# A change to a kernel

A Trainium2 kernel in raw Bass. Each change is traced through the code before it is run; then its result is given, and at the end why.

## The inputs

From the reference program:

~~~python
kernel_name = 'mk_perceiver_d1_seqx_r4_1cd5a0'
~~~

The reference program's inputs, by name, type and shape:

~~~text
x: float32 [4, 64, 256]
ctx_512: float32 [4, 1024, 128]
L0_xattn_Wq: float32 [256, 1024]
L0_xattn_Wk: float32 [128, 1024]
L0_xattn_Wv: float32 [128, 1024]
L0_xattn_Wo: float32 [1024, 256]
L0_xattn_bo: float32 [256]
L0_attn_k: float32 [2048, 256]
L0_attn_v: float32 [2048, 256]
L0_ffn_router_w: float32 [8, 256]
L0_ffn_w1: float32 [8, 256, 1024]
L0_ffn_b1: float32 [8, 1024]
L0_ffn_w2: float32 [8, 1024, 256]
L0_ffn_b2: float32 [8, 256]
~~~

## The kernel

This version passes the check below. Parts that the changes do not touch are left out, as marked.

~~~python
from contextlib import ExitStack
import concourse.bass as bass
from concourse import mybir
F32 = mybir.dt.float32
I32 = mybir.dt.int32
F16 = mybir.dt.float16
ALU = mybir.AluOpType
ACT = mybir.ActivationFunctionType
AX = mybir.AxisListType
P = 128
BANK = 512
EPS = 1e-5
PSCALE = 256.0
WSCALE = 256.0
PARTS = ((0, 0), (0, 1), (1, 0))
def perceiver_kernel(nc, x, ctx_in, wq, wk, wv, wo, bo, bank_k, bank_v, router_w, w1, b1, w2, b2, out):
    B, SEQ, D = x.shape
    KEYS, CD = ctx_in.shape[1:]
    INNER = wq.shape[1]
    HD = 64
    H = INNER // HD
    NBANK = bank_k.shape[0]
    E, _, HID = w1.shape
    CAP = int(SEQ * 2.0 / E) + 1
    TOK = B * SEQ
    NJ = TOK // P
    DC = D // P
    KC = KEYS // P
    MC = INNER // P
    NB = NBANK // P
    HC = HID // P
    TPB = H * SEQ // P
    TILES = B * TPB
    GT = 4
    GROUPS = TILES // GT
    SLOTS = 2 * CAP
    AS = NJ * SLOTS
    RING = 4
    with ExitStack() as stack:
        def sb(name, shape, dt=F32):
            return stack.enter_context(nc.sbuf_tensor(name, shape, dt))
        def sem(name):
            return stack.enter_context(nc.semaphore(name))
# ... lines 44 to 65 left out
        rwT = sb("rwT", [P, DC, E])
        b1_sb = sb("b1_sb", [E * HC, P])
        b1T = sb("b1T", [P, E * HC])
        earlier = sb("earlier", [P, SEQ])
        later = sb("later", [P, SEQ])
        slot_no = sb("slot_no", [P, NJ, AS])
        count17 = sb("count17", [P, CAP], I32)
        bn6 = sb("bn6", [P, NJ, 6])
        mv = sb("mv", [P, NJ, 2])
        vare = sb("vare", [P, NJ])
        rstd = sb("rstd", [P, NJ])
        mhalf = sb("mhalf", [P, 1])
        nmax = sb("nmax", [P, TILES])
        den = sb("den", [P, TILES])
        rden = sb("rden", [P, TILES])
        ssq = sb("ssq", [P, NJ])
        msq = sb("msq", [P, NJ])
        rnorm = sb("rnorm", [P, NJ])
        lmax = sb("lmax", [P, NJ])
        lexp = sb("lexp", [P, NJ, E])
        lsum = sb("lsum", [P, NJ])
        lrec = sb("lrec", [P, NJ])
        prob = sb("prob", [P, NJ, E])
        rank_ge = sb("rank_ge", [P, NJ, E])
        rank_gt = sb("rank_gt", [P, NJ, E])
# ... lines 91 to 97 left out
        aT = region_w[:, :].rearrange("p (m t) -> p m t", m=MC)
        rb = wk_sb[:, 0:BANK]
        def halves(region, n=None):
            return region.bitcast(F16).rearrange("p (w n) -> p w n", w=2)
        qt = halves(region_q[:, :]).rearrange("p w (b h s) -> p w b h s", b=B, h=H)
        ctx_sb = halves(region_c[:, :]).rearrange("p w (b c d) -> p w b c d", b=B, c=KC)
        ctxT = halves(region_x[:, :]).rearrange("p w (n k) -> p w n k", n=2)
        w1_split = halves(region_a[:, :]).rearrange("p w (n c h) -> p w n c h", n=2, c=DC)
        probs = region_p[:, :].rearrange("p (n k) -> p n k", n=3)
        b2_bc = region_p[0:AS, 0:E * D].rearrange("p (e d) -> p e d", e=E)
        pT = halves(region_t[:, :]).rearrange("p w (n c q) -> p w n c q", n=2, c=KC)
        act_bank = region_q[:, :].rearrange("p (j n) -> p j n", j=NJ)
        actT = region_t[:, 4096:8192].rearrange("p (j i t) -> p j i t", j=NJ, i=NB)
        k_sb = region_1[:, :].rearrange("p (i d) -> p i d", i=NB)
        kT = halves(region_k[:, :]).rearrange("p w (c n) -> p w c n", c=DC)
        squares = region_x[:, :]
        xT_split = halves(wk_sb[:, BANK:BANK + DC * TOK]).rearrange("p w (c t) -> p w c t", c=DC)
# ... lines 115 to 118 left out
        def carve(n):
            nonlocal at
            at += n
            return region_k[:, at - n:at]
        own = carve(NJ * E * SLOTS // 2).bitcast(F16).rearrange("p (j e s) -> p j e s", j=NJ, e=E)
        xgT = halves(carve(DC * E * AS)).rearrange("p w (c e s) -> p w c e s", c=DC, e=E)
# ... lines 125 to 135 left out
        ps = stack.enter_context(nc.psum_tensor("ps", [P, 2, 4 * BANK], F32))
        def bank(r, n, width=BANK):
            return ps[:, r, n * BANK:n * BANK + width]
        def score_ps(g):
            return ps[:, 0, (g % 2) * KEYS:(g % 2 + 1) * KEYS]
# ... lines 141 to 163 left out
        gather_dve = sem("gather_dve")
# ... lines 165 to 187 left out
        bank_ps = sem("bank_ps")
# ... lines 189 to 200 left out
        prob_ok = sem("prob_ok")
        spread_ps = sem("spread_ps")
        own_ok = sem("own_ok")
        gather_ps = sem("gather_ps")
        gather_act = sem("gather_act")
        hid_ps = sem("hid_ps")
        hid_in = sem("hid_in")
# ... lines 208 to 217 left out
        SETUP = 2
        extras = {TPB * b + 3: ("ctx", b + 1) for b in range(B - 1)}
        extras.update({TILES - 7 + q: ("k", q) for q in range(4)})
        STEPS = TILES + 2
# ... lines 222 to 226 left out
            if g in extras:
                pair_at[extras[g]] = pairs
                pairs += 1
        def place(h):
            m, r = divmod(h, 2)
            return 2 * (4 * (m // 4) + 2 * (m // 2 % 2) + r) + m % 2
        def even(kind, n):
            return SETUP + 2 * pair_at[kind, n]
        def odd(kind, n):
            return even(kind, n) + 1
        MISC_ORDER = [("r", 0), ("r", 1), ("r", 2), ("r", 3), ("r", 4), ("v", 0), ("v", 1), ("r", 5), ("r", 6), ("r", 7)]
        misc_no = {key: n for n, key in enumerate(MISC_ORDER)}
        block = stack.enter_context(nc.Block())
        @block.sync
        def _(sp):
            def expert(e):
                n = e % RING
                if e < RING:
                    if n == 1:
                        sp.wait_ge(turned, odd("k", 3) + 1)
                    if n == 2:
                        sp.wait_ge(pv_ps, GROUPS)
                    if n == 3:
                        sp.wait_ge(actT_ps, 4 * NJ)
                else:
                    sp.wait_ge(w1_lo, 2 * (e - RING + 1))
                sp.dma_start(w1_sb[n], w1[e].rearrange("(c p) n -> p c n", p=P)).then_inc(w1_in[n], 16)
                if e >= RING:
                    sp.wait_ge(w2_lo, e - RING + 1)
                sp.dma_start(w2_sb[n], w2[e].rearrange("(m p) d -> p m d", p=P)).then_inc(w2_in[n], 16)
            sp.dma_start(x_sb[:, :, :], x.rearrange("(j b) s d -> (b s) j d", j=NJ)).then_inc(x_in, 16)
            wq_v = wq.rearrange("(c p) n -> p c n", p=P)
            sp.dma_start(wq_sb[:, :, 0:BANK], wq_v[:, :, 0:BANK]).then_inc(wq_in[0], 16)
            sp.dma_start(wk_sb[:, :], wk).then_inc(wk_in, 16)
            ctx_v = ctx_in.rearrange("b (p c) d -> b p c d", c=KC)
            sp.dma_start(ctx_in32[:, 0], ctx_v[0]).then_inc(ctx_ld[0], 16)
            sp.dma_start(rw_sb[:, :], router_w).then_inc(rw_in, 16)
            sp.dma_start(b1_sb[:, :], b1.rearrange("e (m p) -> (e m) p", p=P)).then_inc(b1_in, 16)
            sp.dma_start(wq_sb[:, :, BANK:INNER], wq_v[:, :, BANK:INNER]).then_inc(wq_in[1], 16)
            sp.dma_start(bo_bc[:, :], bo.rearrange("(a d) -> a d", a=1).to_broadcast([P, D])).then_inc(bo_in, 16)
            sp.dma_start(ctx_in32[:, 1], ctx_v[1]).then_inc(ctx_ld[1], 16)
            sp.dma_start(wv_sb[:, :], wv).then_inc(wv_in, 16)
            sp.dma_start(wo_sb[:, :, :], wo.rearrange("(m p) d -> p m d", p=P)).then_inc(wo_in, 16)
            sp.dma_start(k_sb, bank_k.rearrange("(p i) d -> p i d", i=NB)).then_inc(k_in, 16)
            sp.dma_start(v_sb[:, :, :], bank_v.rearrange("(p i) d -> p i d", i=NB)).then_inc(v_in, 16)
            expert(0)
            for b in range(2, B):
                sp.wait_ge(ctx_lo, b - 1)
                sp.wait_ge(turned, 2 if b == 2 else odd("ctx", b - 2) + 1)
                sp.dma_start(ctx_in32[:, b % 2], ctx_v[b]).then_inc(ctx_ld[b], 16)
            expert(1)
            sp.wait_ge(turned, odd("p", TILES - 1) + 1)
            sp.dma_start(b2_bc, b2.rearrange("(a e) d -> a e d", a=1).to_broadcast([AS, E, D])).then_inc(b2_in, 16)
            expert(2)
            for e in range(RING - 1, E):
                expert(e)
            out_v = out.rearrange("(j b) s d -> j (b s) d", j=NJ)
            for j in range(NJ):
                sp.wait_ge(fin_ok, j + 1)
                sp.dma_start(out_v[j], fin[:, j]).then_inc(out_done, 16)
            sp.wait_ge(out_done, 16 * NJ)
        @block.gpsimd
        def _(pool):
            steps = 0
            def link(ins):
                nonlocal steps
                steps += 1
                ins.then_inc(pool_step, 1)
                pool.wait_ge(pool_step, steps)
            def power():
                pool.tensor_tensor(rstd[:, lo:hi], vare[:, lo:hi], mhalf[:, 0:1].to_broadcast([P, hi - lo]),
                                   ALU.pow).then_inc(rstd_ok, 1)
            link(pool.memset(mhalf[:, :], -0.5))
            link(pool.memset(ident[:, :], 0.0))
            pool.affine_select(out=ident[:, :], in_=ident[:, :], compare_op=ALU.not_equal, fill=1.0,
                               base=0, pattern=[[-1, P]], channel_multiplier=1).then_inc(consts, 1)
            lo, hi = 0, NJ
            pool.wait_ge(var_ok, 1)
            power()
            def context_lo(b):
                pool.wait_ge(ctx_hi, b + 1)
                pool.tensor_tensor(ctx_sb[:, 1, b], ctx_in32[:, b % 2], ctx_sb[:, 0, b], ALU.subtract).then_inc(ctx_lo, 1)
            def second_lo(e):
                pool.wait_ge(w2_hi, e + 1)
                pool.tensor_tensor(w2_split[e % 3][:, 1], w2_sb[e % RING], w2_split[e % 3][:, 0],
                                   ALU.subtract).then_inc(w2_lo, 1)
            context_lo(0)
            pool.wait_ge(bo_in, 16)
            pool.wait_ge(x_in, 16)
            for j in range(NJ):
                pool.tensor_tensor(x1[:, j], x_sb[:, j], bo_bc[:, :], ALU.add).then_inc(resid, 1)
            for m, sign in ((earlier, 1), (later, -1)):
                link(pool.memset(m[:, :], 1.0))
                for n in range(P // SEQ):
                    rows = m[n * SEQ:(n + 1) * SEQ, :]
                    link(pool.affine_select(out=rows, in_=rows, compare_op=ALU.is_gt, fill=0.0,
                                            base=0, pattern=[[-sign, SEQ]], channel_multiplier=sign))
            link(pool.iota(count17[:, :], pattern=[[1, CAP]], base=0, channel_multiplier=0))
            link(pool.memset(slot_no[:, :, :], -1.0))
            for j in range(NJ):
                for n in range(2):
                    at_ = j * SLOTS + n * CAP
                    link(pool.tensor_copy(slot_no[64 * n:64 * n + 64, j, at_:at_ + CAP], count17[64 * n:64 * n + 64, :]))
            pool.sem_inc(consts, 1)
            for b in range(1, B):
                context_lo(b)
            n = 1
            for j, kind in ((0, "ln"), (0, "bank"), (1, "ln"), (0, "ln"), (1, "bank"), (1, "ln")):
                lo, hi = j, j + 1
                n += 1
                if kind == "ln":
                    pool.wait_ge(var_ok, n)
                    power()
                else:
                    pool.wait_ge(var_ok, n)
                    pool.tensor_tensor(rnorm[:, lo:hi], msq[:, lo:hi], mhalf[:, 0:1], ALU.pow).then_inc(rstd_ok, 1)
                    if j == NJ - 1:
                        second_lo(0)
                        second_lo(1)
            for e in range(2, E):
                second_lo(e)
        @block.tensor
        def _(pe):
            def free_unit(u):
                if u >= 2:
                    pe.wait_ge(turn_dve, u - 1)
            def turn(u, blocks):
                free_unit(u)
                for dst, src, idn in blocks:
                    mm = pe.transpose(dst, src, idn)
                mm.then_inc(turned, 1)
            def turn_pair(u, sources):
                for half in range(2):
                    turn(u + half, [(bank(1, half)[:, n * P:(n + 1) * P], src, ident[:, :])
                                    for n, src in enumerate(sources[half])])
            def turn_ctx(b, u):
                pe.wait_ge(ctx_ld[b], 16)
                turn_pair(u, [[ctx_in32[:, b % 2, c] for c in range(4 * half, 4 * half + 4)] for half in range(2)])
# ... lines 365 to 372 left out
            for m in range(MC):
                mm = pe.transpose(bank(1, 2 + m // 4)[:, (m % 4) * P:(m % 4 + 1) * P], wk_sb[:, m * P:(m + 1) * P], ident[:, :])
                if m % 4 == 3:
                    mm.then_inc(wkT_ps, 1)
            def queries(m, dst):
                for mm_ in (m, m + 1):
                    for c in range(DC):
                        mm = pe.matmul(dst[:, (mm_ % 2) * TOK:(mm_ % 2 + 1) * TOK], wq_sb[:, c, mm_ * P:(mm_ + 1) * P],
                                       xT[:, c, :], start=(c == 0), stop=(c == DC - 1))
                mm.then_inc(q_ps, 1)
            def query_keys(m, dsts):
                for mm_ in (m, m + 1):
                    for r in range(2):
                        mm = pe.matmul(dsts[r].rearrange("p (b q s) -> p b q s", b=B, q=2)[:, :, mm_ % 2, :],
                                       wkT[64 * r:64 * r + 64, mm_, :], qhT[64 * r:64 * r + 64, mm_, :],
                                       start=True, stop=True)
                        if mm_ % 2:
                            mm.then_inc(qk_ps, 1)
# ... lines 391 to 400 left out
            def scores(g):
                b, t = divmod(g, TPB)
                if t == 0:
                    pe.wait_ge(turn_dve, 2 if b == 0 else odd("ctx", b) + 1)
                if g < TPB:
                    pe.wait_ge(qk_lo, max(g + 1, 4 if g < 2 else 0))
                if g >= 2:
                    pe.wait_ge(exped, g - 1)
# ... lines 409 to 414 left out
            def turn_probs(g):
                pe.wait_ge(exped, g + 1)
                turn_pair(even("p", g), [[probs[:, g % 3, c * P:(c + 1) * P] for c in range(4 * half, 4 * half + 4)]
                                         for half in range(2)])
            def spread_recip(k):
                pe.wait_ge(recip, k + 1)
                n = misc_no["r", k]
                if n:
                    pe.wait_ge(misc_act, n)
                else:
                    pe.wait_ge(small_ok, 1)
                if k == 5:
                    pe.wait_ge(x1_ok, 1)
                if k == 6:
                    pe.wait_ge(x1T_ok, 1)
                for q in range(GT):
                    g = GT * k + q
                    mm = pe.transpose(bank(1, MISC)[:, q * P:(q + 1) * P], rden[:, g:g + 1].to_broadcast([P, P]), ident[:, :])
                mm.then_inc(misc_ps, 1)
            def attend(k, c):
                b = k * GT // TPB
                if c == 0:
                    pe.wait_ge(turn_dve, odd("p", GT * k + GT - 1) + 1)
                    pe.wait_ge(ctx_lo, b + 1)
                    if k:
                        pe.wait_ge(attended, k)
                for cw, pw in PARTS:
                    mm = pe.matmul(bank(1, PV), ctx_sb[:, cw, b, c], pT[:, pw, k % 2, c, :],
                                   start=(c == 0 and cw + pw == 0), stop=(c == KC - 1 and cw == 1))
                if c == KC - 1:
                    mm.then_inc(pv_ps, 1)
            def values(j, half):
                if j == 0 and half == 0:
                    pe.wait_ge(wv_in, 16)
                if half == 0:
                    pe.wait_ge(attended, 4 * j + 4)
                if j == 0:
                    dst = bank(1, MISC)
                    pe.wait_ge(misc_act, misc_no["v", half])
                else:
                    dst = bank(1, half)
                    if half == 0:
                        pe.wait_ge(turn_dve, odd("p", TILES - 1) + 1)
                for m in range(4 * half, 4 * half + 4):
                    for r in range(2):
                        h = 2 * m + r
                        mm = pe.matmul(dst[64 * r:64 * r + 64, (m % 4) * P:(m % 4 + 1) * P], wv_sb[:, h * HD:(h + 1) * HD],
                                       oT[:, place(h), j * P:(j + 1) * P], start=True, stop=True)
                mm.then_inc(misc_ps if j == 0 else vp_ps, 1)
            def project(j):
                pe.wait_ge(wo_in, 16)
                if j == 0:
                    pe.wait_ge(misc_act, misc_no["v", 1] + 1)
                else:
                    pe.wait_ge(vp_out, 2)
                    pe.wait_ge(misc_act, len(MISC_ORDER))
                for m in range(MC):
                    mm = pe.matmul(bank(1, MISC)[:, 0:D], aT[:, m, :], wo_sb[:, m, :], start=(m == 0), stop=(m == MC - 1))
                mm.then_inc(wo_ps, 1)
            def turn_x1(j):
                pe.wait_ge(normed, NJ + j + 1)
                dst = bank(1, MISC)
                if j:
                    pe.wait_ge(x1_ok, 2)
                for c in range(DC):
                    mm = pe.transpose(dst[:, c * P:(c + 1) * P], xn[:, j, c * P:(c + 1) * P], ident[:, :])
                mm.then_inc(x1T_ps, 1)
            def bank_scores(j):
                pe.wait_ge(x1T_ok, j + 1)
                if j == 0:
                    pe.wait_ge(turn_dve, odd("k", 3) + 1)
                    pe.wait_ge(exped, TILES)
                else:
                    pe.wait_ge(attended, GROUPS)
                    pe.wait_ge(vp_out, 2)
                for c in range(DC):
                    for xw, kw in PARTS:
                        for n in range(4):
                            mm = pe.matmul(bank(j, n), xT_split[:, xw, c, j * P:(j + 1) * P],
                                           kT[:, kw, c, n * BANK:(n + 1) * BANK],
                                           start=(c == 0 and xw + kw == 0), stop=(c == DC - 1 and xw == 1))
                mm.then_inc(bank_ps, 1)
            def turn_bank(j):
                pe.wait_ge(gelued, j + 1)
                for u in range(4):
                    for n in range(4):
                        i = 4 * u + n
                        mm = pe.transpose(bank(j, u)[:, n * P:(n + 1) * P], act_bank[:, j, i * P:(i + 1) * P], ident[:, :])
                    mm.then_inc(actT_ps, 1)
            def bank_values(j, half):
                pe.wait_ge(v_in, 16)
                pe.wait_ge(actT_act, 2 * j + 2)
                pe.wait_ge(actT_dve, 2 * j + 2)
                for i in range(half * NB // 2, (half + 1) * NB // 2):
                    mm = pe.matmul(bank(j, 0)[:, 0:D], actT[:, j, i, :], v_sb[:, i, :], start=(i == 0), stop=(i == NB - 1))
                if half:
                    mm.then_inc(bank_out, 1)
            def turn_x2(j):
                pe.wait_ge(normed, 2 * NJ + j + 1)
                for c in range(DC):
                    mm = pe.transpose(bank(j, 1)[:, c * P:(c + 1) * P], xn[:, j, c * P:(c + 1) * P], ident[:, :])
                mm.then_inc(x2T_ps, 1)
            def router(j):
                pe.wait_ge(x2T_ok, j + 1)
                for c in range(DC):
                    mm = pe.matmul(bank(j, 1)[:, D:D + E], xT[:, c, j * P:(j + 1) * P], rwT[:, c, :],
                                   start=(c == 0), stop=(c == DC - 1))
                mm.then_inc(logit_ps, 1)
            def spread_prob(j):
                pe.wait_ge(prob_ok, j + 1)
                for e in range(E):
                    dst = bank(j, 2 + e // 4)[:, (e % 4) * P:(e % 4 + 1) * P]
                    pe.transpose(dst, prob[:, j, e:e + 1].to_broadcast([P, P]), ident[:, :])
                    mm = pe.transpose(dst[0:SEQ, SEQ:P], prob[0:SEQ, j, e:e + 1].to_broadcast([SEQ, SEQ]), ident[0:SEQ, 0:SEQ])
                    if e % 4 == 3:
                        mm.then_inc(spread_ps, 1)
            def gather(j):
                pe.wait_ge(own_ok, j + 1)
                pe.wait_ge(xn_lo, j + 1)
                for c in range(DC):
                    for w in range(2):
                        mm = pe.matmul(bank(j, 2 * c + w)[:, 0:E * SLOTS], xn_split[:, w, j, c * P:(c + 1) * P], own[:, j],
                                       start=True, stop=True)
                        mm.then_inc(gather_ps, 1)
            def expert_up(e):
                pe.wait_ge(w1_lo, 2 * (e + 1))
                if e == 0:
                    pe.wait_ge(gather_act, NJ * DC)
                    pe.wait_ge(gather_dve, NJ * DC)
                if e >= 2:
                    pe.wait_ge(hid_in, 2 * (e - 1))
                for m in range(HC):
                    for c in range(DC):
                        for ww, xw in PARTS:
                            mm = pe.matmul(bank(0, 2 * (e % 2) + m // 4)[:, (m % 4) * AS:(m % 4 + 1) * AS],
                                           w1_split[:, ww, e % 2, c, m * P:(m + 1) * P], xgT[:, xw, c, e, :],
                                           start=(c == 0 and ww + xw == 0), stop=(c == DC - 1 and ww == 1))
                    if m % 4 == 3:
                        mm.then_inc(hid_ps, 1)
            def turn_gated(e):
                pe.wait_ge(gated_ok, e + 1)
                if e:
                    pe.wait_ge(gatedT_ok, e)
                for j in range(NJ):
                    mm = pe.transpose(bank(1, 0)[0:AS, j * P:(j + 1) * P], gated[:, e % 2, j, :], ident[:, :])
                mm.then_inc(gatedT_ps, 1)
            def expert_down(e):
                pe.wait_ge(w2_lo, e + 1)
                pe.wait_ge(hid_split, 2 * (e + 1))
                if e:
                    pe.wait_ge(y_ok, e)
                for ww, hw in PARTS:
                    for m in range(HC):
                        mm = pe.matmul(bank(1, 1)[0:AS, 0:D], h_split[:, hw, e % 2, m, :], w2_split[e % 3][:, ww, m, :],
                                       start=(m == 0 and ww + hw == 0), stop=(m == HC - 1 and ww == 1))
                mm.then_inc(y_ps, 1)
            def mix(e):
                pe.wait_ge(y_ok, e + 1)
                pe.wait_ge(gatedT_ok, e + 1)
                for j in range(NJ):
                    mm = pe.matmul(bank(1, 2 + j)[:, 0:D], gatedT[:, e % 2, j * P:(j + 1) * P], y_sb[:, e % 2, :],
                                   start=(e == 0), stop=(e == E - 1))
                mm.then_inc(mixed, 1)
            for g in range(STEPS):
# ... lines 579 to 611 left out
                if g == 29:
                    pe.wait_ge(misc_act, misc_no["r", 5] + 1)
                    turn_x1(0)
                if g in extras:
                    kind, n = extras[g]
                    if kind == "ctx":
                        if n >= 2:
                            pe.wait_ge(scored, TPB * (n - 1))
                        turn_ctx(n, even("ctx", n))
                    else:
                        pe.wait_ge(k_in, 16)
                        turn_pair(even("k", n), [[k_sb[:, 4 * n + q, c * P:(c + 1) * P] for q in range(4)]
                                                 for c in range(DC)])
            bank_scores(0)
            spread_recip(GROUPS - 1)
            for c in range(KC):
                attend(GROUPS - 1, c)
            turn_bank(0)
            values(1, 0)
            values(1, 1)
            project(1)
            bank_values(0, 0)
            bank_values(0, 1)
            turn_x1(1)
            bank_scores(1)
            turn_x2(0)
            router(0)
            turn_bank(1)
            spread_prob(0)
            bank_values(1, 0)
            bank_values(1, 1)
            gather(0)
            turn_x2(1)
            router(1)
            spread_prob(1)
            gather(1)
            expert_up(0)
            turn_gated(0)
            for e in range(E):
                if e + 1 < E:
                    expert_up(e + 1)
                if e:
                    mix(e - 1)
                if e + 1 < E:
                    turn_gated(e + 1)
                expert_down(e)
            mix(E - 1)
        @block.scalar
        def _(act):
            def copy_turned(u, dst, scale=None):
                act.wait_ge(turned, u + 1)
                if scale:
                    act.mul(dst, bank(1, u % 2), scale).then_inc(turn_act, 1)
                else:
                    act.copy(dst, bank(1, u % 2)).then_inc(turn_act, 1)
            def context_hi(b):
                act.wait_ge(ctx_ld[b], 16)
                act.copy(ctx_sb[:, 0, b], ctx_in32[:, b % 2]).then_inc(ctx_hi, 1)
            qk_banks = [bank(0, 2), bank(0, 3), bank(0, 0), bank(0, 1)] + 2 * [bank(1, PV), bank(1, MISC)]
            def qk_hi_part(n):
                act.wait_ge(qk_ps, n + 1)
                act.mul(qt[:, 0, :, 2 * n:2 * n + 2, :], qk_banks[n].rearrange("p (b q s) -> p b q s", b=B, q=2),
                        HD ** -0.5).then_inc(qk_hi, 1)
# ... lines 675 to 680 left out
            for half in range(2):
                copy_turned(half, ctxT[:, 0, 0, half * BANK:(half + 1) * BANK])
            for n in range(4):
                qk_hi_part(n)
            context_hi(0)
            def misc_copy(key, dst):
                act.wait_ge(misc_ps, misc_no[key] + 1)
                if key[0] == "r":
                    act.mul(dst, bank(1, MISC), 1.0 / PSCALE).then_inc(misc_act, 1)
                else:
                    act.copy(dst, bank(1, MISC)).then_inc(misc_act, 1)
            def x1_turned(j):
                act.wait_ge(x1T_ps, j + 1)
                act.copy(xT_split[:, 0, :, j * P:(j + 1) * P], bank(1, MISC, D)).then_inc(x1T_hi, 1)
            def recip_copy(k):
                if k:
                    act.wait_ge(attended, k)
                misc_copy(("r", k), rb)
# ... lines 699 to 733 left out
            def bank_norm(j):
                act.wait_ge(bank_ps, j + 1)
                act.activation(squares, ps[:, j, :], ACT.Square, accum_out=ssq[:, j:j + 1]).then_inc(squared, 1)
            def bank_gelu(j):
                act.wait_ge(squared, j + 1)
                act.wait_ge(rstd_ok, (3, 6)[j])
                act.activation(act_bank[:, j, :], ps[:, j, :], ACT.Gelu, scale=rnorm[:, j:j + 1]).then_inc(gelued, 1)
            def bank_turned(j):
                for u in range(2):
                    act.wait_ge(actT_ps, 4 * j + u + 1)
                    act.copy(actT[:, j, 4 * u:4 * u + 4, :], bank(j, u)).then_inc(actT_act, 1)
            def x2_turned(j):
                act.wait_ge(x2T_ps, j + 1)
                act.copy(xT[:, :, j * P:(j + 1) * P], bank(j, 1, D)).then_inc(x2T_ok, 1)
            def tokens_hi(j):
                act.wait_ge(normed, 2 * NJ + j + 1)
                act.copy(xn_split[:, 0, j, :], xn[:, j, :]).then_inc(xn_hi, 1)
            def router_exp(j):
                act.wait_ge(lmax_ok, j + 1)
                act.activation(lexp[:, j, :], bank(j, 1)[:, D:D + E], ACT.Exp, bias=lmax[:, j:j + 1],
                               accum_out=lsum[:, j:j + 1]).then_inc(lexp_ok, 1)
            def gathered(j):
                for c in range(DC):
                    act.wait_ge(gather_ps, 2 * (DC * j + c) + 1)
                    act.copy(xgT[:, 0, c, :, j * SLOTS:(j + 1) * SLOTS],
                             bank(j, 2 * c)[:, 0:E * SLOTS].rearrange("p (e s) -> p e s", e=E)).then_inc(gather_act, 1)
            def first_hi(e):
                act.wait_ge(w1_in[e % RING], 16 * (e // RING + 1))
                if e >= 2:
                    act.wait_ge(hid_ps, 2 * (e - 1))
                else:
                    act.wait_ge(vp_ps, 2)
                for c in range(DC):
                    act.mul(w1_split[:, 0, e % 2, c], w1_sb[e % RING][:, c], WSCALE).then_inc(w1_hi, 1)
            def second_hi(e):
                act.wait_ge(w2_in[e % RING], 16 * (e // RING + 1))
                if e == 0:
                    act.wait_ge(turned, odd("ctx", B - 1) + 1)
                    act.wait_ge(ctx_lo, B)
                elif e == 1:
                    act.wait_ge(wo_ps, NJ)
                elif e == 2:
                    act.wait_ge(own_ok, NJ)
                else:
                    act.wait_ge(y_ps, e - 2)
                act.copy(w2_split[e % 3][:, 0], w2_sb[e % RING]).then_inc(w2_hi, 1)
            bank_norm(0)
            recip_copy(GROUPS - 1)
            bank_gelu(0)
            bank_turned(0)
            for half in range(2):
                act.wait_ge(vp_ps, half + 1)
                act.copy(aT[:, 4 * half:4 * half + 4, :], bank(1, half)).then_inc(vp_out, 1)
            first_hi(0)
            first_hi(1)
            x1_turned(1)
            second_hi(0)
            second_hi(1)
            x2_turned(0)
            bank_norm(1)
            bank_gelu(1)
            bank_turned(1)
            router_exp(0)
            tokens_hi(0)
            gathered(0)
            x2_turned(1)
            tokens_hi(1)
            router_exp(1)
            act.wait_ge(prob_ok, 1)
            act.activation(lexp[:, 0, 0:1], mhalf[:, 0:1], ACT.Gelu)
            gathered(1)
            for e in range(E):
                act.wait_ge(gatedT_ps, e + 1)
                if e >= 2:
                    act.wait_ge(mixed, e - 1)
                act.copy(gatedT[:, e % 2, :], bank(1, 0)[0:AS, 0:TOK]).then_inc(gatedT_ok, 1)
                for half in range(2):
                    act.wait_ge(hid_in, 2 * e + half + 1)
                    if e >= 2:
                        act.wait_ge(hid_split, 2 * (e - 2) + half + 1)
                    act.activation(h_act[:, e % 2, 4 * half:4 * half + 4, :], h_in[:, e % 2, 4 * half:4 * half + 4, :],
                                   ACT.Gelu).then_inc(hid_ok, 1)
                if e + 2 < E:
                    first_hi(e + 2)
                    second_hi(e + 2)
        @block.vector
        def _(dve):
            steps = 0
            def link(ins):
                nonlocal steps
                steps += 1
                ins.then_inc(dve_step, 1)
                dve.wait_ge(dve_step, steps)
            def lo_part(dst, hi, src, scale=None):
                if scale:
                    return dve.scalar_tensor_tensor(out=dst, in0=src, scalar=scale, in1=hi, op0=ALU.mult,
                                                    op1=ALU.subtract)
                return dve.tensor_tensor(dst, src, hi, ALU.subtract)
            def lo_turned(u, split, scale=None):
                dve.wait_ge(turn_act, u + 1)
                lo_part(split(1), split(0), bank(1, u % 2), scale).then_inc(turn_dve, 1)
            variances = 0
            def variance(src, js):
                nonlocal variances
                for j in js:
                    link(dve.bn_stats(bn6[:, j, :], src[:, j, :]))
                for j in js:
                    link(dve.bn_aggr(mv[:, j, :], bn6[:, j, :]))
                variances += 1
                dve.tensor_scalar(vare[:, js[0]:js[-1] + 1], mv[:, js[0]:js[-1] + 1, 1], EPS, None,
                                  ALU.add).then_inc(var_ok, 1)
                return variances
            def normalise(src, js, n):
                dve.wait_ge(rstd_ok, n)
                for j in js:
                    dve.tensor_scalar(xn[:, j, :], src[:, j, :], mv[:, j, 0:1], rstd[:, j:j + 1], ALU.subtract,
                                      ALU.mult).then_inc(normed, 1)
# ... lines 851 to 853 left out
            def qk_lo_part(n):
                dve.wait_ge(qk_hi, n + 1)
                lo_part(qt[:, 1, :, 2 * n:2 * n + 2, :].rearrange("p b q s -> p b (q s)"),
                        qt[:, 0, :, 2 * n:2 * n + 2, :].rearrange("p b q s -> p b (q s)"),
                        qk_banks[n].rearrange("p (b t) -> p b t", b=B), HD ** -0.5).then_inc(qk_lo, 1)
# ... lines 859 to 866 left out
            def scale_attended(k):
                dve.wait_ge(pv_ps, k + 1)
                dve.wait_ge(misc_act, misc_no["r", k] + 1)
                b, tq = divmod(k, 2)
                dve.tensor_tensor(oT[:, 8 * tq:8 * tq + 8, b * SEQ:(b + 1) * SEQ],
                                  bank(1, PV).rearrange("p (h s) -> p h s", s=SEQ),
                                  rb[:, :].rearrange("p (h s) -> p h s", s=SEQ), ALU.mult).then_inc(attended, 1)
            def x1_lo(j):
                dve.wait_ge(x1T_hi, j + 1)
                lo_part(xT_split[:, 1, :, j * P:(j + 1) * P], xT_split[:, 0, :, j * P:(j + 1) * P],
                        bank(1, MISC, D).rearrange("p (c t) -> p c t", c=DC)).then_inc(x1T_ok, 1)
            def first_lo(e):
                for c in range(DC):
                    dve.wait_ge(w1_hi, DC * e + c + 1)
                    lo_part(w1_split[:, 1, e % 2, c], w1_split[:, 0, e % 2, c], w1_sb[e % RING][:, c],
                            WSCALE).then_inc(w1_lo, 1)
            def gathered(j):
                for c in range(DC):
                    dve.wait_ge(gather_ps, 2 * (DC * j + c) + 2)
                    dve.tensor_copy(xgT[:, 1, c, :, j * SLOTS:(j + 1) * SLOTS],
                                    bank(j, 2 * c + 1)[:, 0:E * SLOTS].rearrange("p (e s) -> p e s",
                                                                                 e=E)).then_inc(gather_dve, 1)
            def tokens_lo(j):
                dve.wait_ge(xn_hi, j + 1)
                lo_part(xn_split[:, 1, j, :], xn_split[:, 0, j, :], xn[:, j, :]).then_inc(xn_lo, 1)
            def residual1(j):
                dve.wait_ge(wo_ps, j + 1)
                dve.wait_ge(resid, NJ)
                dve.tensor_tensor(x1[:, j, :], bank(1, MISC)[:, 0:D], x1[:, j, :], ALU.add).then_inc(x1_ok, 1)
                dve.wait_ge(x1_ok, j + 1)
            def mean_square(j):
                nonlocal variances
                dve.wait_ge(squared, j + 1)
                variances += 1
                dve.tensor_scalar(msq[:, j:j + 1], ssq[:, j:j + 1], 1.0 / NBANK, None, ALU.mult).then_inc(var_ok, 1)
            def bank_turned(j):
                for u in range(2, 4):
                    dve.wait_ge(actT_ps, 4 * j + u + 1)
                    dve.tensor_copy(actT[:, j, 4 * u:4 * u + 4, :], bank(j, u)).then_inc(actT_dve, 1)
            def residual2(j):
                dve.wait_ge(bank_out, j + 1)
                dve.tensor_tensor(x2[:, j, :], bank(j, 0)[:, 0:D], x1[:, j, :], ALU.add).then_inc(x2_ok, 1)
                dve.wait_ge(x2_ok, j + 1)
            def router_max(j):
                dve.wait_ge(logit_ps, j + 1)
                dve.tensor_reduce(lmax[:, j:j + 1], bank(j, 1)[:, D:D + E], AX.X, ALU.max, negate=True).then_inc(lmax_ok, 1)
            def router_prob(j):
                dve.wait_ge(lexp_ok, j + 1)
                link(dve.reciprocal(lrec[:, j:j + 1], lsum[:, j:j + 1]))
                dve.tensor_scalar(prob[:, j, :], lexp[:, j, :], lrec[:, j:j + 1], None, ALU.mult).then_inc(prob_ok, 1)
            def ranks(j):
                for e in range(E):
                    if e % 4 == 0:
                        dve.wait_ge(spread_ps, 2 * j + e // 4 + 1)
                    src = bank(j, 2 + e // 4)[:, (e % 4) * P + SEQ:(e % 4 + 1) * P]
                    dve.scalar_tensor_tensor(out=compared[:, 0, e, :], in0=src, scalar=prob[:, j, e:e + 1], in1=earlier[:, :],
                                             op0=ALU.is_ge, op1=ALU.mult, accum_out=rank_ge[:, j, e:e + 1])
                    last = dve.scalar_tensor_tensor(out=compared[:, 1, e, :], in0=src, scalar=prob[:, j, e:e + 1],
                                                    in1=later[:, :], op0=ALU.is_gt, op1=ALU.mult,
                                                    accum_out=rank_gt[:, j, e:e + 1])
                link(last)
                link(dve.tensor_tensor(rank[:, j, :], rank_ge[:, j, :], rank_gt[:, j, :], ALU.add))
                dve.tensor_tensor(own[:, j], slot_no[:, j:j + 1, j * SLOTS:(j + 1) * SLOTS].to_broadcast([P, E, SLOTS]),
                                  rank[:, j, :].rearrange("p (e a) -> p e a", a=1).to_broadcast([P, E, SLOTS]),
                                  ALU.is_equal).then_inc(own_ok, 1)
            for g in range(STEPS):
                if g >= 10 and (g - 10) % GT == 0:
                    scale_attended((g - 10) // GT)
                if g < TILES:
# ... lines 936 to 947 left out
                if g >= 2:
                    q = g - 2
                    if q % GT == 0 and q // GT >= 2:
                        dve.wait_ge(pv_ps, q // GT - 1)
                    for half in range(2):
                        lo_turned(even("p", q) + half, lambda w: pT[:, w, q // GT % 2, 4 * half:4 * half + 4,
                                                                   (q % GT) * P:(q % GT + 1) * P], PSCALE)
                if g >= 5 and (g - 5) % GT == 0:
                    k = (g - 5) // GT
                    dve.wait_ge(exped, GT * k + GT)
                    dve.reciprocal(rden[:, GT * k:GT * k + GT], den[:, GT * k:GT * k + GT]).then_inc(recip, 1)
                if g in extras:
                    kind, n = extras[g]
                    for half in range(2):
                        if kind == "ctx":
                            lo_turned(even("ctx", n) + half, lambda w: ctxT[:, w, n % 2, half * BANK:(half + 1) * BANK])
                        else:
                            lo_turned(even("k", n) + half, lambda w: kT[:, w, half, n * BANK:(n + 1) * BANK])
                if g == 25:
                    residual1(0)
                    ln2 = variance(x1, [0])
                if g == 26:
                    normalise(x1, [0], ln2)
                if g == 29:
                    x1_lo(0)
            scale_attended(GROUPS - 2) if (STEPS - 1 - 10) // GT < GROUPS - 2 else None
            mean_square(0)
            scale_attended(GROUPS - 1)
            bank_turned(0)
            residual1(1)
            normalise(x1, [1], variance(x1, [1]))
            x1_lo(1)
            residual2(0)
            normalise(x2, [0], variance(x2, [0]))
            first_lo(0)
            first_lo(1)
            mean_square(1)
            router_max(0)
            bank_turned(1)
            router_prob(0)
            tokens_lo(0)
            ranks(0)
            residual2(1)
            normalise(x2, [1], variance(x2, [1]))
            gathered(0)
            router_max(1)
            router_prob(1)
            tokens_lo(1)
            ranks(1)
            gathered(1)
            def gate(e):
                if e >= 2:
                    dve.wait_ge(gatedT_ps, e - 1)
                for j in range(NJ):
                    last = dve.tensor_scalar(gated[:, e % 2, j, :], slot_no[:, j, :], rank[:, j, e:e + 1],
                                             prob[:, j, e:e + 1], ALU.is_equal, ALU.mult)
                last.then_inc(gated_ok, 1)
            def add_b1(e):
                for half in range(2):
                    dve.wait_ge(hid_ps, 2 * e + half + 1)
                    if e >= 2:
                        dve.wait_ge(hid_ok, 2 * (e - 2) + half + 1)
                    at_ = e * HC + 4 * half
                    dve.scalar_tensor_tensor(
                        out=h_in[:, e % 2, 4 * half:4 * half + 4, :],
                        in0=bank(0, 2 * (e % 2) + half)[:, 0:4 * AS].rearrange("p (m s) -> p m s", m=4),
                        scalar=1.0 / WSCALE, op0=ALU.mult, op1=ALU.add,
                        in1=b1T[:, at_:at_ + 4].rearrange("p (m a) -> p m a", a=1).to_broadcast([P, 4, AS]),
                    ).then_inc(hid_in, 1)
            def split_hidden(e):
                if e >= 2:
                    dve.wait_ge(y_ps, e - 1)
                for half in range(2):
                    dve.wait_ge(hid_ok, 2 * e + half + 1)
                    part = slice(4 * half, 4 * half + 4)
                    link(dve.tensor_copy(h_split[:, 0, e % 2, part, :], h_act[:, e % 2, part, :]))
                    lo_part(h_split[:, 1, e % 2, part, :], h_split[:, 0, e % 2, part, :],
                            h_act[:, e % 2, part, :]).then_inc(hid_split, 1)
# ... lines 1026 to 1029 left out
            for e in range(E):
# ... lines 1031 to 1038 left out
                if e >= 2:
                    dve.wait_ge(mixed, e - 1)
                dve.tensor_tensor(y_sb[:, e % 2, :], bank(1, 1)[0:AS, 0:D], b2_bc[:, e, :], ALU.add).then_inc(y_ok, 1)
            dve.wait_ge(mixed, E)
            for j in range(NJ):
                dve.tensor_tensor(fin[:, j, :], bank(1, 2 + j)[:, 0:D], x2[:, j, :], ALU.add).then_inc(fin_ok, 1)
_INS = ['x', 'ctx_512', 'L0_xattn_Wq', 'L0_xattn_Wk', 'L0_xattn_Wv', 'L0_xattn_Wo', 'L0_xattn_bo', 'L0_attn_k',
        'L0_attn_v', 'L0_ffn_router_w', 'L0_ffn_w1', 'L0_ffn_b1', 'L0_ffn_w2', 'L0_ffn_b2']
_OUTS = [((4, 64, 256), 'float32')]
def kernel(**inputs):
# ... lines 1049 to 1054 left out
    for name in _INS:
        a = _np.ascontiguousarray(inputs[name])
        arrays[f"in_{name}_dram"] = a
        args.append(nc.dram_tensor(f"in_{name}_dram", a.shape, _mybir.dt.from_np(a.dtype), kind="ExternalInput").ap())
    for i, (shape, dtype) in enumerate(_OUTS):
        dt = _mybir.dt.from_np(_np.dtype(dtype))
        args.append(nc.dram_tensor(f"out_{i}_dram", shape, dt, kind="ExternalOutput").ap())
# ... lines 1062 to 1066 left out
~~~

## The check

Each version is built for the chip and then run in the instruction-level simulator with its race detector on. The run must end, and the outputs must be finite and agree with the reference within bounds. A version can fail by a data race, a semaphore race, a deadlock, NaN or inf, wrong values, a read of memory that it has not written, or a refusal by the build. The simulator fills memory that was never written with NaN and refuses most reads of bytes that still belong to an earlier tile. The race detector takes semaphore waits and drains, with what follows from them, as order. Queue order serves between TensorE's matmuls and transposes, except in the row-tile case below; on another engine it does not order a compute instruction's write after an earlier compute instruction's read, whatever the distance. It also counts as data races, when nothing orders them, two engines on one PSUM bank and 32-partition quadrant, reads included; two matmuls from different row tiles of one tiling mode into one bank and quadrant; and two Pool instructions in which different Q7 cores both read or both write the same 16 partitions, the cores being counted from each operand's start partition. A wait on an engine's compute instruction covers its earlier compute instructions. Most reads of SBUF or PSUM bytes last written under another tensor's name are refused, padding included.

## Change 1, to the kernel above

~~~diff
--- before.py
+++ after.py
@@ -75,6 +75,7 @@
         vare = sb("vare", [P, NJ])
         rstd = sb("rstd", [P, NJ])
         mhalf = sb("mhalf", [P, 1])
+        unread = sb("unread", [P, 1])
         nmax = sb("nmax", [P, TILES])
         den = sb("den", [P, TILES])
         rden = sb("rden", [P, TILES])
@@ -337,12 +338,11 @@
                 if kind == "ln":
                     pool.wait_ge(var_ok, n)
                     power()
+                    if n in (4, 5):
+                        second_lo(n - 4)
                 else:
                     pool.wait_ge(var_ok, n)
                     pool.tensor_tensor(rnorm[:, lo:hi], msq[:, lo:hi], mhalf[:, 0:1], ALU.pow).then_inc(rstd_ok, 1)
-                    if j == NJ - 1:
-                        second_lo(0)
-                        second_lo(1)
             for e in range(2, E):
                 second_lo(e)
         @block.tensor
@@ -479,7 +479,7 @@
                 for c in range(DC):
                     mm = pe.transpose(dst[:, c * P:(c + 1) * P], xn[:, j, c * P:(c + 1) * P], ident[:, :])
                 mm.then_inc(x1T_ps, 1)
-            def bank_scores(j):
+            def bank_scores(j, c, parts):
                 pe.wait_ge(x1T_ok, j + 1)
                 if j == 0:
                     pe.wait_ge(turn_dve, odd("k", 3) + 1)
@@ -487,13 +487,13 @@
                 else:
                     pe.wait_ge(attended, GROUPS)
                     pe.wait_ge(vp_out, 2)
-                for c in range(DC):
-                    for xw, kw in PARTS:
-                        for n in range(4):
-                            mm = pe.matmul(bank(j, n), xT_split[:, xw, c, j * P:(j + 1) * P],
-                                           kT[:, kw, c, n * BANK:(n + 1) * BANK],
-                                           start=(c == 0 and xw + kw == 0), stop=(c == DC - 1 and xw == 1))
-                mm.then_inc(bank_ps, 1)
+                for xw, kw in parts:
+                    for n in range(4):
+                        mm = pe.matmul(bank(j, n), xT_split[:, xw, c, j * P:(j + 1) * P],
+                                       kT[:, kw, c, n * BANK:(n + 1) * BANK],
+                                       start=(c == 0 and xw + kw == 0), stop=(c == DC - 1 and xw == 1))
+                if c == DC - 1 and parts[-1] == PARTS[-1]:
+                    mm.then_inc(bank_ps, 1)
             def turn_bank(j):
                 pe.wait_ge(gelued, j + 1)
                 for u in range(4):
@@ -526,7 +526,7 @@
                     dst = bank(j, 2 + e // 4)[:, (e % 4) * P:(e % 4 + 1) * P]
                     pe.transpose(dst, prob[:, j, e:e + 1].to_broadcast([P, P]), ident[:, :])
                     mm = pe.transpose(dst[0:SEQ, SEQ:P], prob[0:SEQ, j, e:e + 1].to_broadcast([SEQ, SEQ]), ident[0:SEQ, 0:SEQ])
-                    if e % 4 == 3:
+                    if e % 2:
                         mm.then_inc(spread_ps, 1)
             def gather(j):
                 pe.wait_ge(own_ok, j + 1)
@@ -536,20 +536,22 @@
                         mm = pe.matmul(bank(j, 2 * c + w)[:, 0:E * SLOTS], xn_split[:, w, j, c * P:(c + 1) * P], own[:, j],
                                        start=True, stop=True)
                         mm.then_inc(gather_ps, 1)
-            def expert_up(e):
+            def expert_up(e, slots):
                 pe.wait_ge(w1_lo, 2 * (e + 1))
-                if e == 0:
-                    pe.wait_ge(gather_act, NJ * DC)
-                    pe.wait_ge(gather_dve, NJ * DC)
+                if e < 2:
+                    tiles = (slots.stop + SLOTS - 1) // SLOTS
+                    pe.wait_ge(gather_act, tiles * DC)
+                    pe.wait_ge(gather_dve, tiles * DC)
                 if e >= 2:
                     pe.wait_ge(hid_in, 2 * (e - 1))
                 for m in range(HC):
+                    hid = bank(0, 2 * (e % 2) + m // 4)
                     for c in range(DC):
                         for ww, xw in PARTS:
-                            mm = pe.matmul(bank(0, 2 * (e % 2) + m // 4)[:, (m % 4) * AS:(m % 4 + 1) * AS],
-                                           w1_split[:, ww, e % 2, c, m * P:(m + 1) * P], xgT[:, xw, c, e, :],
+                            mm = pe.matmul(hid[:, (m % 4) * AS + slots.start:(m % 4) * AS + slots.stop],
+                                           w1_split[:, ww, e % 2, c, m * P:(m + 1) * P], xgT[:, xw, c, e, slots],
                                            start=(c == 0 and ww + xw == 0), stop=(c == DC - 1 and ww == 1))
-                    if m % 4 == 3:
+                    if m % 4 == 3 and slots.stop == AS:
                         mm.then_inc(hid_ps, 1)
             def turn_gated(e):
                 pe.wait_ge(gated_ok, e + 1)
@@ -622,7 +624,8 @@
                         pe.wait_ge(k_in, 16)
                         turn_pair(even("k", n), [[k_sb[:, 4 * n + q, c * P:(c + 1) * P] for q in range(4)]
                                                  for c in range(DC)])
-            bank_scores(0)
+            for c in range(DC):
+                bank_scores(0, c, PARTS)
             spread_recip(GROUPS - 1)
             for c in range(KC):
                 attend(GROUPS - 1, c)
@@ -631,25 +634,29 @@
             values(1, 1)
             project(1)
             bank_values(0, 0)
+            turn_x1(1)
             bank_values(0, 1)
-            turn_x1(1)
-            bank_scores(1)
+            bank_scores(1, 0, PARTS)
             turn_x2(0)
+            bank_scores(1, 1, PARTS[:1])
             router(0)
+            bank_scores(1, 1, PARTS[1:])
+            spread_prob(0)
             turn_bank(1)
-            spread_prob(0)
+            gather(0)
             bank_values(1, 0)
             bank_values(1, 1)
-            gather(0)
+            expert_up(0, slice(0, SLOTS))
             turn_x2(1)
             router(1)
+            expert_up(1, slice(0, SLOTS))
             spread_prob(1)
             gather(1)
-            expert_up(0)
+            expert_up(0, slice(SLOTS, AS))
             turn_gated(0)
             for e in range(E):
                 if e + 1 < E:
-                    expert_up(e + 1)
+                    expert_up(e + 1, slice(SLOTS if e == 0 else 0, AS))
                 if e:
                     mix(e - 1)
                 if e + 1 < E:
@@ -765,6 +772,8 @@
                     act.wait_ge(vp_ps, 2)
                 for c in range(DC):
                     act.mul(w1_split[:, 0, e % 2, c], w1_sb[e % RING][:, c], WSCALE).then_inc(w1_hi, 1)
+            def load_table(function):
+                act.activation(unread[:, :], mhalf[:, :], function)
             def second_hi(e):
                 act.wait_ge(w2_in[e % RING], 16 * (e // RING + 1))
                 if e == 0:
@@ -786,21 +795,23 @@
                 act.copy(aT[:, 4 * half:4 * half + 4, :], bank(1, half)).then_inc(vp_out, 1)
             first_hi(0)
             first_hi(1)
-            x1_turned(1)
             second_hi(0)
             second_hi(1)
+            x1_turned(1)
+            load_table(ACT.Exp)
             x2_turned(0)
+            router_exp(0)
+            load_table(ACT.Gelu)
+            tokens_hi(0)
             bank_norm(1)
             bank_gelu(1)
             bank_turned(1)
-            router_exp(0)
-            tokens_hi(0)
+            load_table(ACT.Exp)
             gathered(0)
             x2_turned(1)
             tokens_hi(1)
             router_exp(1)
-            act.wait_ge(prob_ok, 1)
-            act.activation(lexp[:, 0, 0:1], mhalf[:, 0:1], ACT.Gelu)
+            load_table(ACT.Gelu)
             gathered(1)
             for e in range(E):
                 act.wait_ge(gatedT_ps, e + 1)
@@ -916,8 +927,8 @@
                 dve.tensor_scalar(prob[:, j, :], lexp[:, j, :], lrec[:, j:j + 1], None, ALU.mult).then_inc(prob_ok, 1)
             def ranks(j):
                 for e in range(E):
-                    if e % 4 == 0:
-                        dve.wait_ge(spread_ps, 2 * j + e // 4 + 1)
+                    if e % 2 == 0:
+                        dve.wait_ge(spread_ps, (E * j + e) // 2 + 1)
                     src = bank(j, 2 + e // 4)[:, (e % 4) * P + SEQ:(e % 4 + 1) * P]
                     dve.scalar_tensor_tensor(out=compared[:, 0, e, :], in0=src, scalar=prob[:, j, e:e + 1], in1=earlier[:, :],
                                              op0=ALU.is_ge, op1=ALU.mult, accum_out=rank_ge[:, j, e:e + 1])
@@ -974,22 +985,22 @@
             mean_square(0)
             scale_attended(GROUPS - 1)
             bank_turned(0)
+            first_lo(0)
             residual1(1)
             normalise(x1, [1], variance(x1, [1]))
+            first_lo(1)
             x1_lo(1)
             residual2(0)
             normalise(x2, [0], variance(x2, [0]))
-            first_lo(0)
-            first_lo(1)
-            mean_square(1)
             router_max(0)
-            bank_turned(1)
             router_prob(0)
             tokens_lo(0)
+            mean_square(1)
             ranks(0)
+            bank_turned(1)
+            gathered(0)
             residual2(1)
             normalise(x2, [1], variance(x2, [1]))
-            gathered(0)
             router_max(1)
             router_prob(1)
             tokens_lo(1)
~~~

### Trace

1. Hunks in diff order.
- New SBUF tile `unread` [P, 1].
- Pool: `second_lo(0)` and `second_lo(1)` move to after the `power()` of n=4 and n=5; semaphores `w2_hi`, `w2_lo`.
- `bank_scores(j, c, parts)`: split per chunk and part list; `bank_ps` increments only on the last part of c=DC-1.
- `spread_prob`: `spread_ps` increments at every odd e instead of at `e % 4 == 3`.
- `expert_up(e, slots)`: column slices of bank(0, ·); gather waits depend on `tiles`; `hid_ps` increments only when `slots.stop == AS`.
- PE order: `bank_scores(1, ·)` interleaved with `turn_x2(0)` and `router(0)`; partial `expert_up` calls move earlier.
- ACT: new `load_table`, writing `unread` from `mhalf`, called four times; order changed; the wait on `prob_ok` and the Gelu into `lexp` removed.
- DVE `ranks`: waits `spread_ps >= (E*j+e)//2+1` at even e.
- DVE order: `first_lo`, `mean_square(1)`, `bank_turned(1)`, `gathered(0)` move.

2. Sizes. The output is (4, 64, 256), so B=4, SEQ=64, D=256, TOK=256, NJ=2, DC=2. The name `count17` gives CAP=17, so int(128/E)=16 and E=8; SLOTS=34, AS=68. This agrees with `bank(j, 2 + e // 4)`, which spans banks 2 and 3 for e=0..7.

3. `spread_prob(0)` against `ranks(0)`.
PE writes `dst = bank(j, 2 + e // 4)[:, (e % 4) * P:(e % 4 + 1) * P]` with a full 128-partition transpose, then a second transpose into partitions 0..63. For e=0..3 the target is bank(0, 2), columns 0, 128, 256, 384.
Increments: after e=1 `spread_ps`=1, after e=3 it is 2, after e=5 it is 3, after e=7 it is 4.
DVE waits for j=0: e=0 needs 1, e=2 needs 2, e=4 needs 3, e=6 needs 4. For j=1 they are 5 to 8. Each wait covers the columns the next two experts read, so the data dependence holds.
Question: is the bank free of PE writes while DVE reads? At e=0 DVE passes with `spread_ps`=1 and reads bank(0, 2) columns 64..127 on all 128 partitions, then 192..255 for e=1. PE continues at once with e=2 and e=3, writing bank(0, 2) columns 256..511 on all four quadrants. The loop in `spread_prob` has only `pe.wait_ge(prob_ok, j + 1)` at its head, and nothing inside waits on DVE. DVE's reads for e=0, 1 do not wait for `spread_ps`=2 either.
In the old code the wait at `e % 4 == 0` came after the whole bank was written, so reader and writer were always on different banks. That guard is gone.
The Trainium skill, "PSUM — Partial Sum Buffer", states that two engines on one bank and quadrant collide even at different addresses, and that PSUM is to be guarded by bank. The check counts this as a data race. The same pair recurs in bank(0, 3) for e=4..7 and in banks (1, 2), (1, 3). This is an unordered PSUM bank conflict on every schedule.

4. Could a deadlock come before it? The counts of `var_ok` in DVE order are: setup 1, `variance(x1,[0])` 2, `mean_square(0)` 3, `variance(x1,[1])` 4, `variance(x2,[0])` 5, `mean_square(1)` 6, `variance(x2,[1])` 7. Pool's list gives n=2..7 as ln0, bank0, ln1, ln0, bank1, ln1, which matches, and `bank_gelu` waits `rstd_ok` (3, 6).
Pool after n=4 runs `second_lo(0)`, needing `w2_hi`>=1 from ACT's `second_hi(0)`. That follows `first_hi(1)`, which needs `w1_in[1]`. SP's `expert(1)` waits only on `turned` from the main loop, and the weights of experts 0 and 1 need no `w1_lo`. `second_hi(1)` waits `wo_ps`>=2 from `project(1)`, which needs `vp_out`>=2 and `misc_act`, both earlier on ACT. None of these waits on the `rstd_ok` Pool still owes.
DVE's `first_lo(0)` needs `w1_hi` 1, 2 from `first_hi(0)`, which needs `vp_ps`>=2 from `values(1, ·)`, which needs `attended`>=8 from `scale_attended(GROUPS - 1)`, earlier on DVE. No cycle appears.

5. The PE chain up to `spread_prob(0)`. `turn_x1(1)` needs `normed`>=4, given by `normalise(x1,[1])`. `bank_values(0,1)` raises `bank_out`=1. `bank_scores(1,0)` needs `x1T_ok`>=2 from `x1_lo(1)`, behind `x1_turned(1)` on ACT. `turn_x2(0)` needs `normed`>=5, which needs n=5 on Pool, after `second_lo(0)`. `router(0)` needs `x2_turned(0)`; `router_max(0)`, `router_exp(0)` and `router_prob(0)` follow without needing `bank_norm(1)`. `ranks(0)` comes after `mean_square(1)`, which needs `squared`>=2, hence `bank_ps`=2, raised before `spread_prob(0)` on PE. The racing pair is reached.

6. The split accumulation of `bank_scores(1, ·)`. It writes banks (1, 0..3). The interleaved `turn_x2(0)` and `router(0)` write bank(0, 1), so no `start` clears the bits of the open group. `start` falls on c=0, part (0,0). With `PARTS[:1]` the last part is (0,0), so there is no increment; with `PARTS[1:]` it is (1,0), so `bank_ps` ends at 2 as before. MISC is defined in left-out lines; the `x1T_ok`>=2 wait places these writes after the reads of `bank(1, MISC, D)`.

7. The split `expert_up`. `expert_up(0, slice(0, 34))` has `tiles`=1 and waits for `gather_act`, `gather_dve`>=2, which cover the reads of banks (0, 0..3) by `gathered(0)`. Each m group finishes before the next `start`, and the PSUM page says `first_mm` clears bits and not data, so the first-half columns survive the later second-half groups. `hid_ps` still rises twice per expert. `expert_up(1, slice(0, 34))` writes banks (0, 2), (0, 3) after `gather(0)` waited on `own_ok`, which follows `ranks(0)`.

8. `load_table`. Four ACT writes to `unread` have no semaphore of their own, though later ACT instructions that ACT waits on (`squared`) cover earlier ones. The first call reads `mhalf`, written by Pool's linked memset before `rstd_ok`=1, and ACT has already waited `rstd_ok`>=3 in `bank_gelu(0)`. The write-after-write between calls one and two may also be flagged; it would be a data race as well. The removed `prob_ok` wait guarded only the removed write into `lexp`.

9. Moved readers of aliased regions. `first_lo(0)` writes `w1_split` low halves after `w1_hi`, which follows `vp_ps`>=2, the same chain as before. `squares` overlays `region_x`; the carving of `w2_split`, `compared` and `xn_split` is left out, so overlaps there are not judged. `own` and `xgT` are carved from `region_k`, which holds `kT`. `ranks(0)` writes `own` after `mean_square(1)`, which follows `bank_ps`=2, the last read of `kT`; that overlap is ordered.

10. Weighing. Counts agree, no wait cycle was found, and the new tile is four bytes per partition. The certain fault is step 3: DVE reads bank(0, 2) for experts 0 and 1 while PE writes the same bank and quadrants for experts 2 and 3, with no wait either way. The possible `unread` overlap falls in the same class. The run is expected to stop with a data race.

Verdict before the run: it fails with a data race (chance of passing: 4 in 100).

### Result

The version failed with a data race.

~~~text
PsumBankConflict: PSUM bank conflict (core 0): DVE READ(ps) and the earlier PE WRITE(ps) both use PSUM bank 2, partitions 0-31, and nothing orders them: the earlier instruction is PE instruction #926 and engine DVE is only synchronized with PE instructions through #923.
Prior Instruction I-1366 :  PE Matmult out=[dt.float32@ps_set+1408:[[4096, 128], [1, 128]]] in=[dt.float32@ident_set:[[128, 128], [1, 128]], dt.float32@prob_set+3:[[16, 128], [0, 128]]] start_tensor_calc=True stop_tensor_calc=True is_transpose=True tile_size=(128, 128) tile_position=(0, 0) 
Current Instruction I-3096 : DVE TensorScalarPtr wait:S[spread_ps]>=1 out=[dt.float32@region_x_set:[[2048, 128], [1, 64]], dt.float32@rank_ge_set:[[16, 128], [1, 1]]] in=[dt.float32@ps_set+1088:[[4096, 128], [1, 64]], dt.float32@prob_set:[[16, 128], [1, 1]], dt.float32@earlier_set:[[64, 128], [1, 64]]] op0=AluOpType.is_ge reverse0=False op1=AluOpType.mult reverse1=False apply_transpose=False is_tensor_scalar_addr=False is_scalar_tensor_tensor=True is_tensor_tensor_scan=False negate_second_output=False 
~~~

## Trying a fix

Step 3 found this: DVE's `ranks(0)` read, released by `spread_ps`>=1 and synchronized through PE #923, meets PE transpose #926 (expert 3) in PSUM bank 2. One increment per finished bank, with matching waits, supplies the order for both token tiles and banks 2 and 3.

~~~diff
--- before.py
+++ after.py
@@ -527,5 +527,5 @@
                     pe.transpose(dst, prob[:, j, e:e + 1].to_broadcast([P, P]), ident[:, :])
                     mm = pe.transpose(dst[0:SEQ, SEQ:P], prob[0:SEQ, j, e:e + 1].to_broadcast([SEQ, SEQ]), ident[0:SEQ, 0:SEQ])
-                    if e % 2:
+                    if e % 4 == 3:
                         mm.then_inc(spread_ps, 1)
             def gather(j):
@@ -928,6 +928,6 @@
             def ranks(j):
                 for e in range(E):
-                    if e % 2 == 0:
-                        dve.wait_ge(spread_ps, (E * j + e) // 2 + 1)
+                    if e % 4 == 0:
+                        dve.wait_ge(spread_ps, 2 * j + e // 4 + 1)
                     src = bank(j, 2 + e // 4)[:, (e % 4) * P + SEQ:(e % 4 + 1) * P]
                     dve.scalar_tensor_tensor(out=compared[:, 0, e, :], in0=src, scalar=prob[:, j, e:e + 1], in1=earlier[:, :],
~~~

Counts 1 to 4 now each release a bank whose eight transposes are all issued before the increment, so later PE writes go to another bank, and `own_ok` holds `gather` back. Producer and consumer counts match, so no deadlock enters. The reordered PE, ACT and DVE calls stay. The remaining risk is a hidden fault after `ranks(0)`, in the split `expert_up` or in regions carved in left-out lines; the printed waits appear to cover these. Chance of passing: 90 in 100.

The patched version passed the check.

The pass confirms that the reported pair is ordered; it was not run on a chip. The patch cures the fault: `ranks` passes only after the current bank's last transpose. It gives up the change's early start after two experts, and keeps the reordered calls and the split `expert_up`, which no run tested alone. The code shows another place, untried: `dst` and `src`, with two experts in each of four banks.

## Why change 1 failed

The deciding rule is that two engines may not use one PSUM bank and quadrant unordered, even at disjoint columns. The check states it, and so does the Trainium skill, "PSUM — Partial Sum Buffer". Before the change the same `dst` and `src` lines were protected by the increment at `e % 4 == 3`, after a whole bank.

A chip would likely be harmed (not run): the same page reports `PSUM_COLLISION`, status 1004, and mostly wrong reads when such accesses overlap.

The trace in hindsight. Step 3 decided it and holds.

Step 8's doubt on `unread` ("may also be flagged") closes in the code: `x2_turned(0)` follows the first `load_table` call, and `x2T_ok`, `logit_ps` and `lmax_ok` lead back to `router_exp(0)`, before the second. The patched version keeps these calls and passed.

Step 2 inferred E=8 from a name; the message's `prob_set` row of 16 = NJ·E confirms it. The setup count of `var_ok` in step 4 and MISC in step 6 rested on left-out lines.

To carry over. When a semaphore increment on TensorE's PSUM writes is made finer so that a reader starts earlier, map each count to the banks still to be written. The released reader must not touch a bank and quadrant that TensorE goes on writing without a wait for the reader, even at other columns.
